# A change to a kernel

A Trainium2 kernel in raw Bass. Each change is traced through the code before it is run; then its result is given, and at the end why.

## The inputs

From the reference program:

~~~python
kernel_name = 'mk_cond_seq_d4_seqx_r8_f13a5c'
~~~

The reference program's inputs, by name, type and shape:

~~~text
x: float32 [2, 512, 144]
cond_1152: float32 [2, 144]
L0_cond_Wq: float32 [144, 144]
L0_cond_Wk: float32 [144, 144]
L0_cond_Wv: float32 [144, 144]
L0_cond_Wp: float32 [144, 144]
L0_cond_bp: float32 [144]
L0_cond_W1: float32 [144, 576]
L0_cond_b1: float32 [576]
L0_cond_W2: float32 [576, 144]
L0_cond_b2: float32 [144]
L0_cond_Wa: float32 [144, 864]
L0_cond_ba: float32 [864]
L1_cond_w_qkv: float32 [144, 432]
L1_cond_b_qkv: float32 [432]
L1_cond_w_proj: float32 [144, 144]
L1_cond_b_proj: float32 [144]
L1_cond_w_fc1: float32 [144, 576]
L1_cond_b_fc1: float32 [576]
L1_cond_w_fc2: float32 [576, 144]
L1_cond_b_fc2: float32 [144]
L1_cond_w_ada: float32 [144, 864]
L1_cond_b_ada: float32 [864]
L2_cond_W_qkv: float32 [144, 432]
L2_cond_b_qkv: float32 [432]
L2_cond_W_proj: float32 [144, 144]
L2_cond_b_proj: float32 [144]
L2_cond_W_fc1: float32 [144, 576]
L2_cond_b_fc1: float32 [576]
L2_cond_W_fc2: float32 [576, 144]
L2_cond_b_fc2: float32 [144]
L2_cond_W_ada: float32 [144, 864]
L2_cond_b_ada: float32 [864]
L3_cond_ln1_w: float32 [144]
L3_cond_ln1_b: float32 [144]
L3_cond_wq: float32 [144, 144]
L3_cond_wk: float32 [144, 144]
L3_cond_wv: float32 [144, 144]
L3_cond_wo: float32 [144, 144]
L3_cond_wo_b: float32 [144]
L3_cond_ln2_w: float32 [144]
L3_cond_ln2_b: float32 [144]
L3_cond_fc1_w: float32 [144, 576]
L3_cond_fc1_b: float32 [576]
L3_cond_fc2_w: float32 [576, 144]
L3_cond_fc2_b: float32 [144]
L3_cond_ada_w: float32 [144, 864]
L3_cond_ada_b: float32 [864]
~~~

## The kernel

This version passes the check below. Parts that the changes do not touch are left out, as marked.

~~~python
from contextlib import ExitStack
import concourse.bass as bass
from concourse import mybir
F32 = mybir.dt.float32
F32R = mybir.dt.float32r
BF16 = mybir.dt.bfloat16
ACT = mybir.ActivationFunctionType
ALU = mybir.AluOpType
AX_X = mybir.AxisListType.X
P = 128
LAYERS = 4
B, T, D = 2, 512, 144
HEADS = 16
HD = D // HEADS
HID = 4 * D
TT = T // P
QUAD = 4
GROUPS = HEADS // QUAD
DREM = D - P
REM = 3 * DREM + 2
SROWS = 3 * HD
MROW = SROWS
PADD = 32
SUM = 2 * HD
HT = -(-HID // P)
HLAST = HID - (HT - 1) * P
AT = {"copy": 1, "recip0": 2, "recip1": 2, "norm0": 3, "proj0": 4, "recip2": 3, "recip3": 4, "norm1": 5, "proj1": 6,
      "xhat": 8, "spread": 9, "w1": 10, "w20": 13, "w21": 14, "next_xhat": 16, "entry": 17, "stack": 29}
ENTRY = (1, 2, 3, 4, 8, 9, 10, 11, 6, 7)
GG0 = (6, 7, 8, 9, 11, 10, 13)
MOD, GATES = (1, 3, 5), (2, 4, 6, 8)
FIRST_LEAD = 10
SHIFT_AFTER = 1
PACE = (1, 0, 1, 0, 1, 0, 1, 1, 0, 1, 2, 2, 1, 2, 2, 1, 1, 1, 1, 1, 1, 1, 1, 1, 1, 1, 1, 1, 1, 1, 1, 1)
FIRST_PACE = (1, 1, 1, 2) + (1,) * 28
UNITS = [(l, b, g) for l in range(LAYERS) for b in range(B) for g in range(GROUPS)]
QUARTERS = TT * len(UNITS)
EPS = (1e-6, 1e-6, 1e-6, 1e-5)
MLP_FUNC = (ACT.Silu, ACT.Gelu_apprx_tanh, ACT.Gelu_apprx_tanh, ACT.Gelu)
NEG = -1e30
MODS = 4
NC = 8 + MODS * B
NR = 2 * GROUPS * P + D + HID
SCALE = HD ** -0.5
class Step:
    def __init__(self, kind, a, bj, n, l=0, b=0, half=0, side=0, gg=0, p=0, u=0, t=0, e=None, m=None):
        self.kind, self.a, self.bj, self.n = kind, a, bj, n
        self.l, self.b, self.half = l, b, half
        self.side, self.gg, self.p = side, gg, p
        self.u, self.t, self.e, self.m = u, t, e, m
def make_plan():
# ... lines 52 to 55 left out
    def add(kind, a=0, bb=0, **k):
        plan.append(Step(kind, jobs["a"], jobs["b"], made.get(kind, 0), **k))
        jobs["a"] += a
        jobs["b"] += bb
        made[kind] = made.get(kind, 0) + 1
        if kind == "split":
            side = "split_k" if k["side"] else "split_q"
            made[side] = made.get(side, 0) + 1
    def chain(l, b):
        at = {}
        def put(key, kind, **k):
            at.setdefault(AT[key], []).append((kind, k))
# ... lines 68 to 88 left out
    def entry(l, b):
        at = {0: [("spread", dict(bb=2, l=l, b=b, half=0))]}
        for i, side in enumerate((0, 1) * GROUPS):
            at.setdefault(ENTRY[i], []).append(("qk", dict(bb=1, l=l, b=b, side=side, gg=i // 2)))
            at.setdefault(ENTRY[i] + 1, []).append(("split", dict(b=b, side=side, gg=i // 2)))
        for p in range(2):
            at.setdefault(ENTRY[8 + p], []).append(("v", dict(bb=1, l=l, b=b, p=p)))
        return at
    def place(first, pieces):
        for h, steps in pieces.items():
            dense.setdefault(first + h, []).extend(steps)
    dense = {}
    add("stats", b=0)
    add("mod", l=0)
    add("stack", l=0)
    add("xhat", l=0, b=0, half=0)
    first = entry(0, 0)
    for h in sorted(first):
        if h <= ENTRY[3] + 1:
            for kind, k in first[h]:
                add(kind, **k)
        else:
            dense.setdefault(h - ENTRY[3] - 10, []).extend(first[h])
    for l in range(1, LAYERS):
        dense.setdefault(MOD[l - 1] - FIRST_LEAD, []).append(("mod", dict(l=l)))
    for l in range(LAYERS):
        dense.setdefault(GATES[l] - FIRST_LEAD, []).append(("gates", dict(a=1, l=l)))
    place(-3, {0: [("stats", dict(b=1))]})
    place(1, {0: [("xhat", dict(l=0, b=1, half=0)), ("stack", dict(l=1))]})
    place(2, entry(0, 1))
    for l in range(LAYERS):
        for b in range(B):
            own = 8 * GROUPS * (B * l + b)
            place(own + 17, {0: [("copy", dict(b=b, gg=0))], GG0[0]: [("shuffle", dict(gg=0))]})
            for p in range(TT):
                place(own + 17, {GG0[1 + p]: [("recip", dict(p=p))]})
                if p % 2:
# ... lines 126 to 155 left out
        if e is not None and h in exps_last:
            add("exp", **exps)
    return plan
def span(l, tile):
    return P * tile if l == 0 else 0
def program(nc, A, out):
    plan = make_plan()
    ctx = ExitStack()
    with ctx:
        def sb(name, shape, dt=F32):
            return ctx.enter_context(nc.sbuf_tensor(name, shape, dt))
        def sem(name):
            return ctx.enter_context(nc.semaphore(name))
        X = sb("X", [P, B * TT, D])
        w_qk = sb("w_qk", [P, 2, 2, GROUPS, P])
        w_v = sb("w_v", [P, LAYERS, D])
        w_1 = sb("w_1", [P, 2, HID])
        raw_r = sb("raw_r", [REM, NR])
        w_r = sb("w_r", [REM, 2, NR], F32R)
        w_2 = sb("w_2", [P, LAYERS, HT, D])
        w_p = sb("w_p", [P, LAYERS, 2, D])
        cB = sb("cB", [P, B, D])
        sB = sb("sB", [P, B, D + 1])
# ... lines 179 to 182 left out
        sTb = sb("sTb", [P, B, P])
        sRb = sb("sRb", [P, B, P])
        mod = sb("mod", [P, LAYERS, MODS, B])
# ... lines 186 to 195 left out
        half = sb("half", [P, TT])
# ... lines 197 to 200 left out
        V = sb("V", [P, B, TT, HEADS, PADD])
        probs = sb("probs", [P, 2 * QUAD, T])
        NM = MODS * (D + 1)
        flat = probs[:, :, :].rearrange("p a b -> p (a b)")
        adaT = flat[:, 0:LAYERS * NM].rearrange("p (l n) -> p l n", l=LAYERS)
        ada = flat[:, LAYERS * NM:LAYERS * (NM + 2 * D)].rearrange("p (l n) -> p l n", l=LAYERS)
        prod1 = flat[:, LAYERS * (NM + 2 * D):LAYERS * (NM + 2 * D) + NM]
        part = sb("part", [P, 2, T], F32R)
        full = sb("full", [P, 2, T])
        nmr = sb("nmr", [P, TT])
        mx = sb("mx", [P, TT, QUAD])
        mrow = sb("mrow", [P, TT, P], BF16)
        ctxS = sb("ctxS", [P, T])
        ctxN = sb("ctxN", [P, 2, T])
        flat = ctxN[:, :, :].rearrange("p a b -> p (a b)")
        adar = flat[:, 0:2 * D]
        prod0 = flat[:, 2 * D:2 * D + NM]
        sums = sb("sums", [P, T])
        tmp = sb("tmp", [P, TT, D])
        st = sb("st", [P, TT, 6])
        mv = sb("mv", [P, TT, 2])
        ve = sb("ve", [P, TT])
        rstd = sb("rstd", [P, TT])
        XE = 180
# ... lines 225 to 227 left out
        hrnd = sb("hrnd", [REM, T], F32R)
        hrem = sb("hrem", [REM, T], F32R)
        hid = sb("hid", [P, HT, T])
        adaT3 = hid[:, :, :].rearrange("p a b -> p (a b)")[0:3 * DREM, 0:LAYERS * NM].rearrange(
            "p (l n) -> p l n", l=LAYERS)
        ringA = ctx.enter_context(nc.psum_tensor("ringA", [P, 2, 2, T], F32))
        ringB = ctx.enter_context(nc.psum_tensor("ringB", [P, 3, T], F32))
        ctxP = ctx.enter_context(nc.psum_tensor("ctxP", [P, T], F32))
# ... lines 236 to 240 left out
        ada_in = [sem(f"ada_in{l}") for l in range(LAYERS)]
        gate_in = sem("gate_in")
        prod_ok = sem("prod_ok")
        prod_used = sem("prod_used")
        cleared = sem("cleared")
        consts_ok = sem("consts_ok")
        pool_ops = sem("pool_ops")
        dve_ops = sem("dve_ops")
        silu_c = sem("silu_c")
        silu_b = sem("silu_b")
        mod_ok = sem("mod_ok")
        w_rounded = sem("w_rounded")
        w_ok = sem("w_ok")
        a_ready, a_free = sem("a_ready"), sem("a_free")
# ... lines 255 to 261 left out
        mrow_ok = sem("mrow_ok")
        pv_done = sem("pv_done")
        ctx_free = sem("ctx_free")
        norm_ok = sem("norm_ok")
        stats_ok = sem("stats_ok")
        rstd_ok = sem("rstd_ok")
        xhat_ok = sem("xhat_ok")
# ... lines 269 to 284 left out
        gates_done = max(s.a + 1 for s in plan if s.kind == "gates")
# ... lines 286 to 289 left out
        n_ada = [0] * LAYERS
        n_raw = [0]
        n_gate = [0]
        n_c = [0]
        n_small = [0]
        block = ctx.enter_context(nc.Block())
        def load(eng, semaphore, dst, src, counter, i=0):
            eng.dma_start(dst, src).then_inc(semaphore, 16)
            counter[i] += 16
        def load_qkr(eng, l):
            if l >= 2:
                eng.wait_ge(b_ready, qk_done[l - 2, B - 1])
            if l > 0:
                eng.wait_ge(w_ok, l)
            load(eng, raw_in, raw_r[:, :], A["w_r"][l], n_raw)
            load(eng, w_in[l], w_qk[:, l % 2, :, :, :].rearrange("p s g c -> p (s g c)"), A["w_qk"][l], n_w, l)
        def load_w1(eng, l):
            if l >= 2:
                eng.wait_ge(b_ready, w1_done[l - 2, B - 1])
            load(eng, w_in[l], w_1[:, l % 2, :], A["w_1"][l], n_w, l)
        def load_rest(eng, l):
            load(eng, w_in[l], w_v[:, l, :], A["w_v"][l], n_w, l)
            load(eng, w_in[l], w_p[:, l, :, :], A["w_p"][l], n_w, l)
            load(eng, w_in[l], w_2[:, l, :, :], A["w_2"][l], n_w, l)
        def load_ada(eng, l):
            load(eng, ada_in[l], adaT[:, l, :], A["adaT_main"][l], n_ada, l)
            load(eng, ada_in[l], adaT3[:, l, :], A["adaT_rem"][l], n_ada, l)
        @block.sync
        def _(sp):
            x_v = A["x"].rearrange("b (t p) d -> p (b t) d", p=P)
            load_ada(sp, 0)
            sp.dma_start(X[:, :, :], x_v).then_inc(x_in, 16)
            load_qkr(sp, 0)
            for l in range(1, LAYERS):
                load_ada(sp, l)
            load(sp, gate_in, ada, A["ada_main"], n_gate)
            load(sp, gate_in, adar, A["ada_rem"], n_gate)
            load_rest(sp, 0)
            load_w1(sp, 0)
            def apart(what, u):
                l, b, g = UNITS[u]
                src, dst, sems, side = (Qs, Qz, qz_in, 0) if what == "q" else (Ks, Kz, kz_in, 1)
                sp.wait_ge(qk_ok, qk_job[l, b, side, g].n + 1)
                if u < 2:
                    sp.wait_ge(apart_zero, 1)
                elif what == "q":
                    sp.wait_ge(a_ready, scores_before[4 * (u - 2) + 3])
                else:
                    sp.wait_ge(b_ready, exps_before[4 * (u - 2) + 3])
                for j in range(QUAD):
                    rows = slice(PADD * j, PADD * (j + 1))
                    sp.dma_start(dst[rows, u % 2, j, :].bitcast(F32),
                                 src[rows, b, g, :].bitcast(F32)).then_inc(sems[u % 2], 16)
            requested = projected = stacked = 0
            moved = {"q": 0, "k": 0}
            split, used = {"q": 0, "k": 0}, {"q": 0, "k": 0}
            for s in plan:
                if s.kind == "split":
                    split["qk"[s.side]] += 1
                elif s.kind == "max" and s.m % TT == TT - 1 and s.p == 1:
                    used["q"] += 1
                elif s.kind == "exp" and s.e is not None and s.e % TT == TT - 1 and s.p == 1:
                    used["k"] += 1
                for what in "qk":
                    while moved[what] < min(split[what], used[what] + 2):
                        apart(what, moved[what])
                        moved[what] += 1
                if s.kind == "stack" and s.l + 1 < LAYERS and s.l < 1:
                    load_qkr(sp, s.l + 1)
                    load_w1(sp, s.l + 1)
                    for l in range(1, LAYERS):
                        load_rest(sp, l)
                    requested = 2
                projected += s.kind == "qk" and s.b == B - 1 and s.gg == GROUPS - 1 and s.side == 1
                stacked += s.kind == "stack"
                if 2 <= requested < min(projected + 2, stacked + 1, LAYERS):
                    load_qkr(sp, requested)
                    requested += 1
                if s.kind == "w1" and s.b == B - 1 and s.p == HT - 1 and s.l + 2 < LAYERS:
                    load_w1(sp, s.l + 2)
            out_v = out.rearrange("b (t p) d -> p (b t) d", p=P)
            half_batch = TT // 2
            for i in range(2 * B):
                tiles = slice(i * half_batch, (i + 1) * half_batch)
                sp.wait_ge(x_done, i + 1)
                sp.dma_start(out_v[:, tiles, :], X[:, tiles, :]).then_inc(stored, 16)
            sp.wait_ge(stored, 2 * B * 16)
        @block.scalar
        def _(act):
# ... lines 379 to 384 left out
            load(act, small_in, modr[3 * DREM:REM, :, :, :].rearrange("p a b c -> p (a b c)"),
                 A["modones"], n_small)
            act.wait_ge(c_in, n_c[0])
            nc.scalar.activation(sB[:, :, 0:D], cB[:, :, :], ACT.Silu).then_inc(silu_c, 1)
            nc.scalar.activation(sT[:, :], cT[:, :], ACT.Silu).then_inc(silu_c, 1)
            nc.scalar.activation(sR[:, :], cR[:, :], ACT.Silu).then_inc(silu_c, 1)
            for s in plan:
                if s.kind == "exp" and s.e is not None:
# ... lines 393 to 396 left out
                    for i in range(2):
                        job = s.bj + i
                        j = 2 * s.p + i
                        act.wait_ge(b_ready, job + 1)
                        if s.e < 2 and j == 0:
                            act.wait_ge(a_ready, gates_done)
                            act.wait_ge(mod_ok, LAYERS)
                        if s.e >= 2:
                            act.wait_ge(pv_done, s.e - 1)
                        nc.scalar.activation(probs[:, QUAD * (s.e % 2) + j, q0:T],
                                             ringB[:, job % 3, q0 - base:T - base],
                                             ACT.Exp, scale=SCALE).then_inc(b_free, 1)
                elif s.kind == "spread":
                    v0 = 2 * s.half
                    act.wait_ge(mod_ok, s.l + 1)
                    act.wait_ge(b_ready, s.bj + 1)
                    if s.n >= 1:
                        act.wait_ge(hrem_ok, s.n)
                    for to in (yrem, hrnd):
                        last = nc.scalar.activation(to[:, :], ringB[0:REM, s.bj % 3, :], ACT.Identity,
                                                    scale=modr[:, s.l, v0 + 1, s.b:s.b + 1],
                                                    bias=modr[:, s.l, v0, s.b:s.b + 1])
                    last.then_inc(b_free, 1)
                    act.wait_ge(b_ready, s.bj + 2)
                    nc.scalar.activation(hmain[:, :], ringB[:, (s.bj + 1) % 3, :], ACT.Identity,
                                         scale=mod[:, s.l, v0 + 1, s.b:s.b + 1],
                                         bias=mod[:, s.l, v0, s.b:s.b + 1]).then_inc(b_free, 1)
                elif s.kind == "stack":
                    act.wait_ge(raw_in, 16 * (s.l + 1))
                    if s.l >= 2:
                        act.wait_ge(b_ready, w1_done[s.l - 2, B - 1])
                    nc.scalar.activation(w_r[:, s.l % 2, :], raw_r[:, :], ACT.Copy).then_inc(w_rounded, 1)
                elif s.kind == "qk":
                    act.wait_ge(b_ready, s.bj + 1)
                    if s.n >= 2:
                        act.wait_ge(qk_ok, s.n - 1)
                    nc.scalar.activation(part[:, s.n % 2, :], ringB[:, s.bj % 3, :], ACT.Copy)
                    nc.scalar.activation(full[:, s.n % 2, :], ringB[:, s.bj % 3, :], ACT.Copy).then_inc(b_free, 1)
                elif s.kind == "xhat":
                    act.wait_ge(nmr_ok, s.n + 1)
                    if s.n >= 1:
                        act.wait_ge(b_ready, ln_steps[s.n - 1].bj + 2)
                    for tt in range(TT):
                        last = nc.scalar.activation(xe[:, tt, 0:P], X[:, s.b * TT + tt, 0:P], ACT.Identity,
                                                    scale=rstd[:, tt:tt + 1], bias=nmr[:, tt:tt + 1])
                    last.then_inc(xmain_ok, 1)
                elif s.kind == "v":
                    act.wait_ge(b_ready, s.bj + 1)
                    if s.n == 0:
                        act.wait_ge(cleared, 1)
                    for k in range(2):
                        tt = 2 * s.p + k
# ... lines 449 to 456 left out
                elif s.kind == "w1":
                    rows = P if s.p < HT - 1 else HLAST
                    act.wait_ge(b_ready, s.bj + 1)
                    nc.scalar.activation(hid[0:rows, s.p, :], ringB[0:rows, s.bj % 3, :],
                                         MLP_FUNC[s.l]).then_inc(b_free, 1)
        @block.gpsimd
        def _(pool):
            done = [0]
            def then(ins):
                done[0] += 1
                return ins.then_inc(pool_ops, 1)
            def settled():
                pool.wait_ge(pool_ops, done[0])
            then(nc.gpsimd.memset(half[:, :], -0.5))
            then(nc.gpsimd.memset(sB[:, :, D:D + 1], 1.0))
            then(nc.gpsimd.memset(xe[:, :, D + 2 * DREM:XE], 0.0))
            for m in (ident, identb, maskS, maskT):
                then(nc.gpsimd.memset(m[:, :], 0.0))
            settled()
            for m in (ident, identb):
                then(nc.gpsimd.affine_select(out=m[:, :], in_=m[:, :], compare_op=ALU.not_equal, fill=1.0,
                                             base=0, pattern=[[-1, P]], channel_multiplier=1))
            then(nc.gpsimd.affine_select(out=maskS[:, :], in_=maskS[:, :], compare_op=ALU.is_ge, fill=NEG,
                                         base=0, pattern=[[-1, P]], channel_multiplier=1))
            then(nc.gpsimd.affine_select(out=maskT[:, :], in_=maskT[:, :], compare_op=ALU.is_ge, fill=NEG,
                                         base=0, pattern=[[1, P]], channel_multiplier=-1))
            settled()
            nc.gpsimd.memset(hid[HLAST:HLAST + 1, HT - 1, :], 1.0).then_inc(consts_ok, 1)
            pool.wait_ge(consts_ok, 1)
            def products(l):
                pool.wait_ge(ada_in[l], n_ada[l])
                for b in range(B):
                    if l:
                        pool.wait_ge(prod_used, B * (l - 1) + b + 1)
                    s_b = sB[:, b, :].rearrange("p (a k) -> p a k", a=1).broadcast_to([P, MODS, D + 1])
                    nc.gpsimd.tensor_tensor((prod0, prod1)[b].rearrange("p (v k) -> p v k", v=MODS),
                                            adaT[:, l, :].rearrange("p (v k) -> p v k", v=MODS), s_b,
                                            ALU.mult).then_inc(prod_ok, 1)
            def power(s):
                pool.wait_ge(stats_ok, s.n + 1)
                if s.n >= 1:
                    pool.wait_ge(xhat_ok, s.n)
                    pool.wait_ge(xmain_ok, s.n)
                nc.gpsimd.tensor_tensor(rstd[:, :], ve[:, :], half[:, :], ALU.pow).then_inc(rstd_ok, 1)
            pool.wait_ge(silu_c, 3)
            products(0)
            power(plan_xhat[0])
            then(nc.gpsimd.memset(V[:, :, :, :, HD:PADD], 0.0))
            then(nc.gpsimd.memset(V[:, :, :, :, 0:HD], 0.0))
            settled()
            for b in range(B):
                for sx in range(2):
                    v = V[:, b, :, :, SUM + sx:SUM + sx + 1].rearrange("p t (g s j) c -> p s (t g) (j c)", g=2, s=2)
                    then(nc.gpsimd.memset(v[:, sx], 1.0))
            settled()
            nc.gpsimd.memset(mrow[:, :, :], 0.0).then_inc(cleared, 1)
            then(nc.gpsimd.memset(Qz[:, :, :, :].bitcast(F32), 0.0))
            nc.gpsimd.memset(Kz[:, :, :, :].bitcast(F32), 0.0).then_inc(apart_zero, 1)
            for s in plan:
                if s.kind == "xhat" and s.n >= 1:
                    power(s)
                elif s.kind == "mod" and s.l >= 1:
                    products(s.l)
        @block.vector
        def _(dve):
            done = [0]
            def then(ins):
                done[0] += 1
                return ins.then_inc(dve_ops, 1)
            def settled():
                dve.wait_ge(dve_ops, done[0])
            dve.wait_ge(silu_c, 3)
            dve.wait_ge(consts_ok, 1)
            dve.wait_ge(small_in, n_small[0])
            then(nc.vector.tensor_scalar(sR[:, :], sR[:, :], consts[:, 4:5], consts[:, 5:6], ALU.mult, ALU.add))
# ... lines 532 to 535 left out
            def modulation(s):
                dve.wait_ge(ada_in[s.l], n_ada[s.l])
                for b in range(B):
                    for i, buf in enumerate((ctxS, sums)):
                        n = 2 * (D + 1)
                        s_b = sB[0:3 * DREM, b, :].rearrange("p (a k) -> p a k", a=1).broadcast_to(
                            [3 * DREM, 2, D + 1])
                        then(nc.vector.tensor_tensor(
                            buf[0:3 * DREM, 0:n].rearrange("p (v k) -> p v k", v=2),
                            adaT3[:, s.l, i * n:(i + 1) * n].rearrange("p (v k) -> p v k", v=2), s_b, ALU.mult))
                        shares[i] = done[0]
                    for i, buf in enumerate((ctxS, sums)):
                        dve.wait_ge(dve_ops, shares[i])
                        then(nc.vector.tensor_reduce(
                            modr[0:3 * DREM, s.l, 2 * i:2 * i + 2, b],
                            buf[0:3 * DREM, 0:n].rearrange("p (v k) -> p v k", v=2), AX_X, ALU.add))
                    dve.wait_ge(prod_ok, B * s.l + b + 1)
                    nc.vector.tensor_reduce(
                        mod[:, s.l, :, b], (prod0, prod1)[b].rearrange("p (v k) -> p v k", v=MODS),
                        AX_X, ALU.add).then_inc(prod_used, 1)
                    settled()
                dve.wait_ge(prod_used, B * (s.l + 1))
# ... lines 558 to 562 left out
                if s.l == LAYERS - 1:
# ... lines 564 to 570 left out
                    settled()
                nc.vector.memset(spare[:, s.l:s.l + 1], 0.0).then_inc(mod_ok, 1)
            def statistics(b, tiles):
                for tt in tiles:
                    then(nc.vector.bn_stats(st[:, tt, :], X[:, b * TT + tt, :]))
            def aggregate(tiles):
                for tt in tiles:
                    then(nc.vector.bn_aggr(mv[:, tt, :], st[:, tt, :]))
            def variances(l):
                nc.vector.tensor_scalar(ve[:, :], mv[:, :, 1], EPS[l], None, ALU.add).then_inc(stats_ok, 1)
# ... lines 581 to 596 left out
            def residual(s, h):
# ... lines 598 to 614 left out
                if last_use:
                    add.then_inc(x_done, 1)
                    return
                then(add)
                added[0] = done[0]
                if s.p == 1:
                    dve.wait_ge(dve_ops, first)
                    aggregate((0, 1))
                    dve.wait_ge(dve_ops, added[0])
                    statistics(s.b, tiles)
                    settled()
# ... lines 626 to 629 left out
            added = [0]
            shuffled = [0]
            inverted = [0]
            copies = 0
            norms = 0
            for s in plan:
                if s.kind == "stats":
# ... lines 637 to 646 left out
                elif s.kind == "gates":
                    dve.wait_ge(a_ready, s.a + 1)
                    to = gate[:, s.l, :, :, :].rearrange("p h b d -> p (h b d)")
                    then(nc.vector.tensor_copy(to[:, 0:3 * D], ringA[:, s.a % 2, 0, 0:3 * D]))
# ... lines 651 to 678 left out
                elif s.kind == "shift":
                    l, b, g = UNITS[s.u]
                    dve.wait_ge(a_ready, s.a + 1)
                    nc.vector.tensor_tensor(Qs[:, b, g, :], ringA[:, s.a % 2, 0, :], Qs[:, b, g, :].bitcast(F32),
                                            ALU.add).then_inc(a_free, 1)
                elif s.kind == "xhat":
                    normalise(s)
                elif s.kind == "spread":
                    dve.wait_ge(b_free, s.bj + 1)
                    nc.vector.scalar_tensor_tensor(out=hrem[:, :], in0=hrnd[:, :].bitcast(F32),
                                                   scalar=consts[0:REM, 2:3], in1=yrem[:, :],
                                                   op0=ALU.mult, op1=ALU.add).then_inc(hrem_ok, 1)
                elif s.kind == "split":
                    dve.wait_ge(b_free, qk_steps[s.n].bj + 1)
                    dst = (Ks if s.side else Qs)[:, s.b, s.gg, :]
                    nc.vector.scalar_tensor_tensor(out=dst, in0=part[:, s.n % 2, :].bitcast(F32),
                                                   scalar=consts[:, s.side:s.side + 1],
                                                   in1=full[:, s.n % 2, :], op0=ALU.mult,
                                                   op1=ALU.add).then_inc(qk_ok, 1)
                elif s.kind == "copy":
                    dve.wait_ge(pv_done, 8 * (copies + 1))
                    if norms:
                        dve.wait_ge(norm_ok, norms)
                    nc.vector.tensor_copy(ctxS[:, :], ctxP[:, :]).then_inc(ctx_free, 1)
                    copies += 1
                elif s.kind == "shuffle":
                    dve.wait_ge(ctx_free, copies)
                    mask = [SUM + 1 if HD <= i < 2 * HD or i == SUM + 1 else SUM for i in range(PADD)]
                    then(nc.vector.stream_shuffle(sums[:, :], ctxS[:, :], mask))
                    shuffled[0] = done[0]
                elif s.kind == "recip":
                    cols = slice(s.p * P, (s.p + 1) * P)
                    dve.wait_ge(dve_ops, shuffled[0])
                    then(nc.vector.reciprocal(sums[:, cols], sums[:, cols]))
                    inverted[0] = done[0]
                elif s.kind == "norm":
                    cols = slice(s.p * 2 * P, (s.p + 1) * 2 * P)
                    dve.wait_ge(dve_ops, inverted[0])
                    nc.vector.tensor_tensor(ctxN[:, s.gg, cols], ctxS[:, cols], sums[:, cols],
                                            ALU.mult).then_inc(norm_ok, 1)
                    norms += 1
                elif s.kind == "proj":
# ... lines 721 to 724 left out
        def _(pe):
            def mm(out_, lhsT, rhs, start, stop):
                return nc.tensor.matmul(out_, lhsT, rhs, start=start, stop=stop)
            def claim_a(job):
                if job >= 2:
                    pe.wait_ge(a_free, job - 1)
            def claim_b(job):
                if job >= 3:
                    pe.wait_ge(b_free, job - 2)
            C_V = 2 * GROUPS * P
            C_1 = C_V + D
            def weights(s):
                pe.wait_ge(w_ok, s.l + 1)
                pe.wait_ge(w_in[s.l], n_w[s.l])
            pe.wait_ge(silu_b, 1)
            pe.wait_ge(silu_c, 3)
            for s in plan:
                if s.kind == "gates":
                    claim_a(s.a)
                    pe.wait_ge(gate_in, n_gate[0])
                    rows = slice(PADD * s.l, PADD * s.l + DREM + 1)
                    for h in range(2):
                        for b in range(B):
                            k, at = divmod(h * B + b, 3)
                            o = ringA[:, s.a % 2, k, at * D:(at + 1) * D]
                            mm(o, sTb[:, b, :], ada[:, s.l, h * D:(h + 1) * D], True, False)
                            last = mm(o, sRb[rows, b, :], adar[rows, h * D:(h + 1) * D], False, True)
                    last.then_inc(a_ready, 1)
                elif s.kind == "shift":
                    claim_a(s.a)
                    pe.wait_ge(mrow_ok, s.u + 1)
                    for qt in range(TT):
                        last = mm(ringA[:, s.a % 2, 0, qt * P:(qt + 1) * P], mrow[:, qt, :], identb[:, :], True, True)
                    last.then_inc(a_ready, 1)
                elif s.kind == "exp":
                    def score_t(i):
# ... lines 761 to 768 left out
                        if kt == 0 and j == 0:
                            pe.wait_ge(a_free, shift_job[unit] + 1)
                            pe.wait_ge(kz_in[unit % 2], 16 * QUAD * (unit // 2 + 1))
                        last = mm(ringB[:, job % 3, 0:T - base], Kz[:, unit % 2, j, kt * P:(kt + 1) * P],
                                  Qs[:, b, g, base:T], True, l > 0)
# ... lines 774 to 777 left out
                    def weigh():
# ... lines 779 to 781 left out
                        q0 = span(l, kt)
                        pe.wait_ge(b_free, exps_before[e])
                        if kt == 0 and g == 0:
                            pe.wait_ge(b_free, v_done[l, b])
                        if kt == 0 and g % 2 == 0 and e >= 8:
                            pe.wait_ge(ctx_free, e // 8)
                        for j in range(QUAD):
                            last = mm(ctxP[PADD * j:PADD * (j + 1), q0:T], V[:, b, kt, QUAD * g + j, :],
                                      probs[:, QUAD * (e % 2) + j, q0:T], g % 2 == 0 and kt == 0,
                                      g % 2 == 1 and kt == TT - 1)
                        last.then_inc(pv_done, 1)
                    if s.e is not None:
                        score_t(0)
# ... lines 795 to 798 left out
                elif s.kind == "max":
# ... lines 800 to 804 left out
                    if qt == 0 and s.p == 0:
                        pe.wait_ge(qk_ok, qk_job[l, b, 1, g].n + 1)
                        pe.wait_ge(qz_in[unit % 2], 16 * QUAD * (unit // 2 + 1))
                    for i in range(2):
                        j = 2 * s.p + i
# ... lines 810 to 837 left out
                elif s.kind == "qk":
# ... lines 839 to 844 left out
                    at = (GROUPS * s.side + s.gg) * P
                    mm(ringB[:, s.bj % 3, :], w_r[:, s.l % 2, at:at + P], hrem[:, :], False, True).then_inc(b_ready, 1)
                elif s.kind == "v":
                    claim_b(s.bj)
# ... lines 849 to 854 left out
                elif s.kind == "w1":
                    ln = ln_job[s.l, s.b, 1]
                    weights(s)
                    pe.wait_ge(b_free, ln.bj + 2)
                    pe.wait_ge(hrem_ok, ln.n + 1)
                    m = s.p
                    rows = P if m < HT - 1 else HLAST
# ... lines 862 to 865 left out
                    last.then_inc(b_ready, 1)
                elif s.kind == "w2":
                    claim_a(s.a)
                    pe.wait_ge(b_free, w1_done[s.l, s.b])
                    for i in range(2):
                        tt = 2 * s.p + i
                        o = ringA[:, s.a % 2, 0, i * D:(i + 1) * D]
                        for k in range(HT):
                            rows = P if k < HT - 1 else HLAST + 1
                            last = mm(o, hid[0:rows, k, tt * P:(tt + 1) * P], w_2[0:rows, s.l, k, :],
                                      k == 0, k == HT - 1)
                    last.then_inc(a_ready, 1)
def kernel(**inputs):
    import numpy as np
    import concourse.bacc as bacc
    from concourse.bass_utils import run_bass_kernel_spmd as run
    I = {name: np.asarray(a) for name, a in inputs.items()}
# ... lines 883 to 894 left out
    def stack(w):
        s = np.zeros((w.shape[0], HEADS, PADD), w.dtype)
        s[:, :, 0:SROWS] = np.tile(w.reshape(-1, HEADS, HD), (1, 1, 3))
        return s.reshape(-1, HEADS * PADD)
    w_qk = np.stack([np.concatenate([stack(a[0:P, 0:D]), stack(a[0:P, D:2 * D])], 1) for a in qkv])
# ... lines 900 to 908 left out
    w_1 = np.stack([w[0:P] for w in w1])
    w_2 = np.zeros((LAYERS, P, HT, D), np.float32)
    w_p = np.zeros((LAYERS, P, 2, D), np.float32)
    both = [np.concatenate([a, v[None]], 0).reshape(D + 1, 6, D) for a, v in zip(wa, ba)]
    adaT = np.stack([a[:, [0, 1, 3, 4]].transpose(2, 1, 0).reshape(D, MODS * (D + 1)) for a in both])
    gates = np.stack([a[:, [2, 5]].reshape(D + 1, 2 * D) for a in both], 1)
    ada_rem = np.zeros((P, 2 * D), np.float32)
    c_rem = np.zeros((P, B), np.float32)
    for l in range(LAYERS):
# ... lines 918 to 923 left out
            at = PADD * j + HD * (g % 2)
            w_p[l, at:at + HD, g // 2] = wp[l][h * HD:(h + 1) * HD]
        w_p[l, SUM, 0] = bp[l]
        ada_rem[PADD * l:PADD * l + DREM + 1] = gates[P:, l]
        c_rem[PADD * l:PADD * l + DREM] = I["cond_1152"].T[P:D]
    ln = np.stack([I["L3_cond_ln1_b"], I["L3_cond_ln1_w"], I["L3_cond_ln2_b"], I["L3_cond_ln2_w"]], 1)
    ln_rem = np.concatenate([ln[P:D]] * 3 + [np.zeros((2, 4), np.float32)], 0)
# ... lines 931 to 944 left out
    arrays, args = {}, {}
    for name, a in {"x": I["x"], "c_main": I["cond_1152"].T[0:P], "c_rem": c_rem, "ln_main": ln[0:P],
                    "ln_rem": ln_rem, "w_qk": w_qk, "w_r": w_r, "w_v": w_v, "w_1": w_1, "w_2": w_2, "w_p": w_p,
                    "ada_main": gates[0:P], "ada_rem": ada_rem, "adaT_main": adaT[:, 0:P],
                    "adaT_rem": np.concatenate([adaT[:, P:]] * 3, 1), "c": I["cond_1152"], "consts": consts,
                    "modones": modones.reshape(2, LAYERS * MODS * B)}.items():
        a = np.ascontiguousarray(a)
        arrays[f"in_{name}"] = a
        args[name] = nc.dram_tensor(f"in_{name}", a.shape, mybir.dt.from_np(a.dtype), kind="ExternalInput").ap()
    out = nc.dram_tensor("out_x", (B, T, D), F32, kind="ExternalOutput").ap()
# ... lines 955 to 957 left out
~~~

## The check

Each version is built for the chip and then run in the instruction-level simulator with its race detector on. The run must end, and the outputs must be finite and agree with the reference within bounds. A version can fail by a data race, a semaphore race, a deadlock, NaN or inf, wrong values, a read of memory that it has not written, or a refusal by the build. The simulator fills memory that was never written with NaN and refuses most reads of bytes that still belong to an earlier tile.

## Change 1, to the kernel above

~~~diff
--- before.py
+++ after.py
@@ -27,8 +27,8 @@
 AT = {"copy": 1, "recip0": 2, "recip1": 2, "norm0": 3, "proj0": 4, "recip2": 3, "recip3": 4, "norm1": 5, "proj1": 6,
       "xhat": 8, "spread": 9, "w1": 10, "w20": 13, "w21": 14, "next_xhat": 16, "entry": 17, "stack": 29}
 ENTRY = (1, 2, 3, 4, 8, 9, 10, 11, 6, 7)
-GG0 = (6, 7, 8, 9, 11, 10, 13)
-MOD, GATES = (1, 3, 5), (2, 4, 6, 8)
+GG0 = (0, 7, 8, 9, 11, 10, 13)
+MOD, GATES, STACK1 = (6, 10, 14), (8, 12, 16, 20), 30
 FIRST_LEAD = 10
 SHIFT_AFTER = 1
 PACE = (1, 0, 1, 0, 1, 0, 1, 1, 0, 1, 2, 2, 1, 2, 2, 1, 1, 1, 1, 1, 1, 1, 1, 1, 1, 1, 1, 1, 1, 1, 1, 1)
@@ -100,8 +100,8 @@
     dense = {}
     add("stats", b=0)
     add("mod", l=0)
+    add("xhat", l=0, b=0, half=0)
     add("stack", l=0)
-    add("xhat", l=0, b=0, half=0)
     first = entry(0, 0)
     for h in sorted(first):
         if h <= ENTRY[3] + 1:
@@ -110,16 +110,18 @@
         else:
             dense.setdefault(h - ENTRY[3] - 10, []).extend(first[h])
     for l in range(1, LAYERS):
-        dense.setdefault(MOD[l - 1] - FIRST_LEAD, []).append(("mod", dict(l=l)))
+        dense.setdefault(MOD[l - 1], []).append(("mod", dict(l=l)))
     for l in range(LAYERS):
-        dense.setdefault(GATES[l] - FIRST_LEAD, []).append(("gates", dict(a=1, l=l)))
+        dense.setdefault(GATES[l], []).append(("gates", dict(a=1, l=l)))
     place(-3, {0: [("stats", dict(b=1))]})
-    place(1, {0: [("xhat", dict(l=0, b=1, half=0)), ("stack", dict(l=1))]})
+    place(1, {0: [("xhat", dict(l=0, b=1, half=0))]})
+    place(STACK1, {0: [("stack", dict(l=1))]})
     place(2, entry(0, 1))
     for l in range(LAYERS):
         for b in range(B):
             own = 8 * GROUPS * (B * l + b)
-            place(own + 17, {0: [("copy", dict(b=b, gg=0))], GG0[0]: [("shuffle", dict(gg=0))]})
+            place(own + 17, {0: [("copy", dict(b=b, gg=0))]})
+            place(own + 17, {GG0[0]: [("shuffle", dict(gg=0))]})
             for p in range(TT):
                 place(own + 17, {GG0[1 + p]: [("recip", dict(p=p))]})
                 if p % 2:
@@ -201,10 +203,8 @@
         V = sb("V", [P, B, TT, HEADS, PADD])
         probs = sb("probs", [P, 2 * QUAD, T])
         NM = MODS * (D + 1)
-        flat = probs[:, :, :].rearrange("p a b -> p (a b)")
-        adaT = flat[:, 0:LAYERS * NM].rearrange("p (l n) -> p l n", l=LAYERS)
-        ada = flat[:, LAYERS * NM:LAYERS * (NM + 2 * D)].rearrange("p (l n) -> p l n", l=LAYERS)
-        prod1 = flat[:, LAYERS * (NM + 2 * D):LAYERS * (NM + 2 * D) + NM]
+        tmp_flat = sb("tmp", [P, NM])
+        tmp = tmp_flat[:, 0:TT * D].rearrange("p (t d) -> p t d", d=D)
         part = sb("part", [P, 2, T], F32R)
         full = sb("full", [P, 2, T])
         nmr = sb("nmr", [P, TT])
@@ -214,9 +214,8 @@
         ctxN = sb("ctxN", [P, 2, T])
         flat = ctxN[:, :, :].rearrange("p a b -> p (a b)")
         adar = flat[:, 0:2 * D]
-        prod0 = flat[:, 2 * D:2 * D + NM]
+        prods = (flat[:, 2 * D:2 * D + NM], tmp_flat[:, :])
         sums = sb("sums", [P, T])
-        tmp = sb("tmp", [P, TT, D])
         st = sb("st", [P, TT, 6])
         mv = sb("mv", [P, TT, 2])
         ve = sb("ve", [P, TT])
@@ -228,8 +227,11 @@
         hrnd = sb("hrnd", [REM, T], F32R)
         hrem = sb("hrem", [REM, T], F32R)
         hid = sb("hid", [P, HT, T])
-        adaT3 = hid[:, :, :].rearrange("p a b -> p (a b)")[0:3 * DREM, 0:LAYERS * NM].rearrange(
-            "p (l n) -> p l n", l=LAYERS)
+        adaT = hid[:, :, :].rearrange("p a b -> p (a b)")[:, 0:LAYERS * NM].rearrange("p (l n) -> p l n", l=LAYERS)
+        adaT3 = [(probs[:, :, :] if l == 0 else w_2[:, l, :, :]).rearrange("p a b -> p (a b)")[0:3 * DREM, 0:NM]
+                 for l in range(LAYERS)]
+        gates_w = [w_1[:, 1, 0:2 * D]] + [
+            w_qk[:, 1, :, :, :].rearrange("p a b c -> p (a b c)")[:, i * 2 * D:(i + 1) * 2 * D] for i in range(3)]
         ringA = ctx.enter_context(nc.psum_tensor("ringA", [P, 2, 2, T], F32))
         ringB = ctx.enter_context(nc.psum_tensor("ringB", [P, 3, T], F32))
         ctxP = ctx.enter_context(nc.psum_tensor("ctxP", [P, T], F32))
@@ -241,6 +243,7 @@
         ada_in = [sem(f"ada_in{l}") for l in range(LAYERS)]
         gate_in = sem("gate_in")
         prod_ok = sem("prod_ok")
+        ones_ok = sem("ones_ok")
         prod_used = sem("prod_used")
         cleared = sem("cleared")
         consts_ok = sem("consts_ok")
@@ -262,6 +265,7 @@
         mrow_ok = sem("mrow_ok")
         pv_done = sem("pv_done")
         ctx_free = sem("ctx_free")
+        sums_ok = sem("sums_ok")
         norm_ok = sem("norm_ok")
         stats_ok = sem("stats_ok")
         rstd_ok = sem("rstd_ok")
@@ -313,7 +317,7 @@
             load(eng, w_in[l], w_2[:, l, :, :], A["w_2"][l], n_w, l)
         def load_ada(eng, l):
             load(eng, ada_in[l], adaT[:, l, :], A["adaT_main"][l], n_ada, l)
-            load(eng, ada_in[l], adaT3[:, l, :], A["adaT_rem"][l], n_ada, l)
+            load(eng, ada_in[l], adaT3[l], A["adaT_rem"][l], n_ada, l)
         @block.sync
         def _(sp):
             x_v = A["x"].rearrange("b (t p) d -> p (b t) d", p=P)
@@ -322,7 +326,8 @@
             load_qkr(sp, 0)
             for l in range(1, LAYERS):
                 load_ada(sp, l)
-            load(sp, gate_in, ada, A["ada_main"], n_gate)
+            for l in range(LAYERS):
+                load(sp, gate_in, gates_w[l], A["ada_main"][l], n_gate)
             load(sp, gate_in, adar, A["ada_rem"], n_gate)
             load_rest(sp, 0)
             load_w1(sp, 0)
@@ -354,12 +359,14 @@
                     while moved[what] < min(split[what], used[what] + 2):
                         apart(what, moved[what])
                         moved[what] += 1
-                if s.kind == "stack" and s.l + 1 < LAYERS and s.l < 1:
-                    load_qkr(sp, s.l + 1)
-                    load_w1(sp, s.l + 1)
+                if s.kind == "gates" and s.l == LAYERS - 1:
+                    sp.wait_ge(a_ready, gates_done)
+                    load_qkr(sp, 1)
+                    load_w1(sp, 1)
+                    requested = 2
                     for l in range(1, LAYERS):
+                        sp.wait_ge(mod_ok, l + 1)
                         load_rest(sp, l)
-                    requested = 2
                 projected += s.kind == "qk" and s.b == B - 1 and s.gg == GROUPS - 1 and s.side == 1
                 stacked += s.kind == "stack"
                 if 2 <= requested < min(projected + 2, stacked + 1, LAYERS):
@@ -399,8 +406,7 @@
                         j = 2 * s.p + i
                         act.wait_ge(b_ready, job + 1)
                         if s.e < 2 and j == 0:
-                            act.wait_ge(a_ready, gates_done)
-                            act.wait_ge(mod_ok, LAYERS)
+                            act.wait_ge(mod_ok, 1)
                         if s.e >= 2:
                             act.wait_ge(pv_done, s.e - 1)
                         nc.scalar.activation(probs[:, QUAD * (s.e % 2) + j, q0:T],
@@ -432,6 +438,13 @@
                         act.wait_ge(qk_ok, s.n - 1)
                     nc.scalar.activation(part[:, s.n % 2, :], ringB[:, s.bj % 3, :], ACT.Copy)
                     nc.scalar.activation(full[:, s.n % 2, :], ringB[:, s.bj % 3, :], ACT.Copy).then_inc(b_free, 1)
+                elif s.kind == "copy":
+                    act.wait_ge(pv_done, 8 * (s.n + 1))
+                    if s.n:
+                        act.wait_ge(norm_ok, 2 * s.n)
+                    if s.n == 0:
+                        act.wait_ge(mod_ok, LAYERS)
+                    nc.scalar.activation(ctxS[:, :], ctxP[:, :], ACT.Copy).then_inc(ctx_free, 1)
                 elif s.kind == "xhat":
                     act.wait_ge(nmr_ok, s.n + 1)
                     if s.n >= 1:
@@ -457,6 +470,8 @@
                 elif s.kind == "w1":
                     rows = P if s.p < HT - 1 else HLAST
                     act.wait_ge(b_ready, s.bj + 1)
+                    if s.n == 0:
+                        act.wait_ge(ones_ok, 1)
                     nc.scalar.activation(hid[0:rows, s.p, :], ringB[0:rows, s.bj % 3, :],
                                          MLP_FUNC[s.l]).then_inc(b_free, 1)
         @block.gpsimd
@@ -468,7 +483,6 @@
             def settled():
                 pool.wait_ge(pool_ops, done[0])
             then(nc.gpsimd.memset(half[:, :], -0.5))
-            then(nc.gpsimd.memset(sB[:, :, D:D + 1], 1.0))
             then(nc.gpsimd.memset(xe[:, :, D + 2 * DREM:XE], 0.0))
             for m in (ident, identb, maskS, maskT):
                 then(nc.gpsimd.memset(m[:, :], 0.0))
@@ -481,7 +495,7 @@
             then(nc.gpsimd.affine_select(out=maskT[:, :], in_=maskT[:, :], compare_op=ALU.is_ge, fill=NEG,
                                          base=0, pattern=[[1, P]], channel_multiplier=-1))
             settled()
-            nc.gpsimd.memset(hid[HLAST:HLAST + 1, HT - 1, :], 1.0).then_inc(consts_ok, 1)
+            nc.gpsimd.memset(sB[:, :, D:D + 1], 1.0).then_inc(consts_ok, 1)
             pool.wait_ge(consts_ok, 1)
             def products(l):
                 pool.wait_ge(ada_in[l], n_ada[l])
@@ -489,7 +503,7 @@
                     if l:
                         pool.wait_ge(prod_used, B * (l - 1) + b + 1)
                     s_b = sB[:, b, :].rearrange("p (a k) -> p a k", a=1).broadcast_to([P, MODS, D + 1])
-                    nc.gpsimd.tensor_tensor((prod0, prod1)[b].rearrange("p (v k) -> p v k", v=MODS),
+                    nc.gpsimd.tensor_tensor(prods[b].rearrange("p (v k) -> p v k", v=MODS),
                                             adaT[:, l, :].rearrange("p (v k) -> p v k", v=MODS), s_b,
                                             ALU.mult).then_inc(prod_ok, 1)
             def power(s):
@@ -517,6 +531,9 @@
                     power(s)
                 elif s.kind == "mod" and s.l >= 1:
                     products(s.l)
+                    if s.l == LAYERS - 1:
+                        pool.wait_ge(prod_ok, B * LAYERS)
+                        nc.gpsimd.memset(hid[HLAST:HLAST + 1, HT - 1, :], 1.0).then_inc(ones_ok, 1)
         @block.vector
         def _(dve):
             done = [0]
@@ -542,7 +559,7 @@
                             [3 * DREM, 2, D + 1])
                         then(nc.vector.tensor_tensor(
                             buf[0:3 * DREM, 0:n].rearrange("p (v k) -> p v k", v=2),
-                            adaT3[:, s.l, i * n:(i + 1) * n].rearrange("p (v k) -> p v k", v=2), s_b, ALU.mult))
+                            adaT3[s.l][:, i * n:(i + 1) * n].rearrange("p (v k) -> p v k", v=2), s_b, ALU.mult))
                         shares[i] = done[0]
                     for i, buf in enumerate((ctxS, sums)):
                         dve.wait_ge(dve_ops, shares[i])
@@ -551,7 +568,7 @@
                             buf[0:3 * DREM, 0:n].rearrange("p (v k) -> p v k", v=2), AX_X, ALU.add))
                     dve.wait_ge(prod_ok, B * s.l + b + 1)
                     nc.vector.tensor_reduce(
-                        mod[:, s.l, :, b], (prod0, prod1)[b].rearrange("p (v k) -> p v k", v=MODS),
+                        mod[:, s.l, :, b], prods[b].rearrange("p (v k) -> p v k", v=MODS),
                         AX_X, ALU.add).then_inc(prod_used, 1)
                     settled()
                 dve.wait_ge(prod_used, B * (s.l + 1))
@@ -630,7 +647,6 @@
             added = [0]
             shuffled = [0]
             inverted = [0]
-            copies = 0
             norms = 0
             for s in plan:
                 if s.kind == "stats":
@@ -695,25 +711,22 @@
                                                    scalar=consts[:, s.side:s.side + 1],
                                                    in1=full[:, s.n % 2, :], op0=ALU.mult,
                                                    op1=ALU.add).then_inc(qk_ok, 1)
-                elif s.kind == "copy":
-                    dve.wait_ge(pv_done, 8 * (copies + 1))
+                elif s.kind == "shuffle":
+                    dve.wait_ge(pv_done, 8 * (s.n + 1))
                     if norms:
                         dve.wait_ge(norm_ok, norms)
-                    nc.vector.tensor_copy(ctxS[:, :], ctxP[:, :]).then_inc(ctx_free, 1)
-                    copies += 1
-                elif s.kind == "shuffle":
-                    dve.wait_ge(ctx_free, copies)
                     mask = [SUM + 1 if HD <= i < 2 * HD or i == SUM + 1 else SUM for i in range(PADD)]
-                    then(nc.vector.stream_shuffle(sums[:, :], ctxS[:, :], mask))
-                    shuffled[0] = done[0]
+                    nc.vector.stream_shuffle(sums[:, :], ctxP[:, :], mask).then_inc(sums_ok, 1)
+                    shuffled[0] = s.n + 1
                 elif s.kind == "recip":
                     cols = slice(s.p * P, (s.p + 1) * P)
-                    dve.wait_ge(dve_ops, shuffled[0])
+                    dve.wait_ge(sums_ok, shuffled[0])
                     then(nc.vector.reciprocal(sums[:, cols], sums[:, cols]))
                     inverted[0] = done[0]
                 elif s.kind == "norm":
                     cols = slice(s.p * 2 * P, (s.p + 1) * 2 * P)
                     dve.wait_ge(dve_ops, inverted[0])
+                    dve.wait_ge(ctx_free, shuffled[0])
                     nc.vector.tensor_tensor(ctxN[:, s.gg, cols], ctxS[:, cols], sums[:, cols],
                                             ALU.mult).then_inc(norm_ok, 1)
                     norms += 1
@@ -747,7 +760,7 @@
                         for b in range(B):
                             k, at = divmod(h * B + b, 3)
                             o = ringA[:, s.a % 2, k, at * D:(at + 1) * D]
-                            mm(o, sTb[:, b, :], ada[:, s.l, h * D:(h + 1) * D], True, False)
+                            mm(o, sTb[:, b, :], gates_w[s.l][:, h * D:(h + 1) * D], True, False)
                             last = mm(o, sRb[rows, b, :], adar[rows, h * D:(h + 1) * D], False, True)
                     last.then_inc(a_ready, 1)
                 elif s.kind == "shift":
@@ -785,6 +798,7 @@
                             pe.wait_ge(b_free, v_done[l, b])
                         if kt == 0 and g % 2 == 0 and e >= 8:
                             pe.wait_ge(ctx_free, e // 8)
+                            pe.wait_ge(sums_ok, e // 8)
                         for j in range(QUAD):
                             last = mm(ctxP[PADD * j:PADD * (j + 1), q0:T], V[:, b, kt, QUAD * g + j, :],
                                       probs[:, QUAD * (e % 2) + j, q0:T], g % 2 == 0 and kt == 0,
@@ -866,6 +880,7 @@
                     last.then_inc(b_ready, 1)
                 elif s.kind == "w2":
                     claim_a(s.a)
+                    pe.wait_ge(ones_ok, 1)
                     pe.wait_ge(b_free, w1_done[s.l, s.b])
                     for i in range(2):
                         tt = 2 * s.p + i
@@ -911,7 +926,7 @@
     w_p = np.zeros((LAYERS, P, 2, D), np.float32)
     both = [np.concatenate([a, v[None]], 0).reshape(D + 1, 6, D) for a, v in zip(wa, ba)]
     adaT = np.stack([a[:, [0, 1, 3, 4]].transpose(2, 1, 0).reshape(D, MODS * (D + 1)) for a in both])
-    gates = np.stack([a[:, [2, 5]].reshape(D + 1, 2 * D) for a in both], 1)
+    gates = np.stack([a[:, [2, 5]].reshape(D + 1, 2 * D) for a in both])
     ada_rem = np.zeros((P, 2 * D), np.float32)
     c_rem = np.zeros((P, B), np.float32)
     for l in range(LAYERS):
@@ -924,7 +939,7 @@
             at = PADD * j + HD * (g % 2)
             w_p[l, at:at + HD, g // 2] = wp[l][h * HD:(h + 1) * HD]
         w_p[l, SUM, 0] = bp[l]
-        ada_rem[PADD * l:PADD * l + DREM + 1] = gates[P:, l]
+        ada_rem[PADD * l:PADD * l + DREM + 1] = gates[l, P:]
         c_rem[PADD * l:PADD * l + DREM] = I["cond_1152"].T[P:D]
     ln = np.stack([I["L3_cond_ln1_b"], I["L3_cond_ln1_w"], I["L3_cond_ln2_b"], I["L3_cond_ln2_w"]], 1)
     ln_rem = np.concatenate([ln[P:D]] * 3 + [np.zeros((2, 4), np.float32)], 0)
@@ -945,7 +960,7 @@
     arrays, args = {}, {}
     for name, a in {"x": I["x"], "c_main": I["cond_1152"].T[0:P], "c_rem": c_rem, "ln_main": ln[0:P],
                     "ln_rem": ln_rem, "w_qk": w_qk, "w_r": w_r, "w_v": w_v, "w_1": w_1, "w_2": w_2, "w_p": w_p,
-                    "ada_main": gates[0:P], "ada_rem": ada_rem, "adaT_main": adaT[:, 0:P],
+                    "ada_main": gates[:, 0:P], "ada_rem": ada_rem, "adaT_main": adaT[:, 0:P],
                     "adaT_rem": np.concatenate([adaT[:, P:]] * 3, 1), "c": I["cond_1152"], "consts": consts,
                     "modones": modones.reshape(2, LAYERS * MODS * B)}.items():
         a = np.ascontiguousarray(a)
~~~

### Trace

1. Hunks in the diff's order.
- Constants: `GG0[0]` 6→0; `MOD`, `GATES` move to 6/10/14 and 8/12/16/20; `STACK1` = 30.
- Plan: first `xhat` before first `stack`; `stack` l=1 at step 30; `copy` and `shuffle` both at own+17.
- Buffers: `tmp` becomes a view of `tmp_flat` [P,580]; `prods` lie in `ctxN` and `tmp_flat`; `adaT` in `hid`; `adaT3` in `probs` (l=0) or `w_2[:, l]`; `gates_w` in `w_1[:,1]` and `w_qk[:,1]`.
- Semaphores `ones_ok` and `sums_ok` are new.
- Sync: five gate loads; layer 1's `load_qkr` and `load_w1` and the `load_rest` of layers 1..3 issue at the last `gates` step.
- Scalar: `exp` waits only for `mod_ok` 1; new `copy` branch; `w1` waits for `ones_ok`.
- Pool: ones columns of `sB` move under `consts_ok`; ones row of `hid` moves after the last products.
- Vector: `copy` goes; `shuffle` reads `ctxP`; `norm` waits for `ctx_free`.
- Tensor: gates read `gates_w`; the PV claim also waits for `sums_ok`; `w2` waits for `ones_ok`.
- Host: `gates` is indexed [layer, row, col].

2. Sizes. NM = 4·145 = 580. `hid` has 5·512 = 2560 columns; `adaT` takes 2320. One layer of `w_2` holds 5·144 = 720, enough for 580. `w_qk[:,1]` holds 2·4·128 = 1024, enough for 3·288 = 864. `w_1[:,1]` holds 576, enough for 288. `tmp` needs 576 of 580 columns. Growth is 16 bytes a partition. Host slices match: `gates[:, 0:P][l]` is [128,288] and `gates[l, P:]` is 17 rows.

3. `adaT` in `hid`: could the ones row or an MLP result overwrite it before it is read? The row is `hid[64:65, 4, :]`, columns 2048–2559, and layer 3 of `adaT` spans 1740–2319, so they overlap. Pool runs `products(3)`, then `pool.wait_ge(prod_ok, B * LAYERS)`, value 8, which all eight multiplies must reach. Then the memset raises `ones_ok`. The first `w1` on Scalar has `act.wait_ge(ones_ok, 1)`, and the later ones follow on that queue. The last tile writes rows 0–63 only, so row 64 keeps its ones. `w2` waits for `ones_ok` too.

4. `adaT3`. Layer 0 occupies `probs` rows 0–47, columns 0–579, reaching slots 0 and 1. The first exp writes slot 0 after `act.wait_ge(mod_ok, 1)`, which follows modulation 0. For l ≥ 1, `load_rest` overwrites `w_2[:, l]` after `sp.wait_ge(mod_ok, l + 1)`: 2, 3, 4. Modulation had itself waited for `ada_in[l]`, so the two DMAs are ordered as well.

5. `gates_w`. Tensor waits for `gate_in` at 5·16 = 80, the full count. `load_qkr(1)` and `load_w1(1)` overwrite the regions after `sp.wait_ge(a_ready, gates_done)`. `a_ready` rises with Tensor's jobs, which complete in issue order, so every gate matmul has read by then.

6. Can Sync block for ever at the last `gates` step? Tensor must reach plan step 20 first. The Qz/Kz transfers which earlier plan steps enable were issued in earlier Sync iterations. The `mod_ok` waits up to 4 need the mods at steps 6, 10 and 14. `ada_in` loads issue before the loop. `stack` l=1 at step 30 waits for `raw_in` 32, issued at step 20. With `requested` = 2 at that point, the later condition `min(projected + 2, stacked + 1, LAYERS)` goes on from there. No printed wait points backwards.

7. Product buffers. `prods[1]` shares bytes with `tmp`. Pool writes them behind `prod_used`; Vector reduces them, then waits for `prod_used` = 2(l+1). Layer 3 is done at step 14; the printed residual uses follow the first projection, after step 17. `normalise` and much of `residual` are left out, so another early use of `tmp` cannot be judged. `prods[0]` and `adar` lie in `ctxN`. Norms on Vector come from step 27 on, after its own `gates` steps, the last waiting for that job's `a_ready` at step 20. Both aliases are finished by then.

8. `sB` ones. The memset now raises `consts_ok`, Pool waits for it before `products(0)`, and Vector waits for it before use. The preceding `settled()` still covers the other constants. Scalar writes only columns 0:D, a disjoint range.

9. Removed Vector copy. Its waits were `pv_done` 8(n+1) and `norm_ok`. Scalar now has `pv_done` 8(s.n+1) and `norm_ok` 2·s.n, with two norms per copy. For n=0 it adds `mod_ok` 4, because modulation uses `ctxS` as scratch. Vector's `shuffle` waits for `pv_done` and for `norm_ok` at `norms`. `recip` waits for `sums_ok`, `norm` for `ctx_free` ≥ n+1. For n=0: 8, then 1 and 1; for n=5: 48, then 6 and 6; the last, n=15: 128, then 16 and 16.

10. Does the next PV group overwrite `ctxP` before both readers end? At e = 8, Tensor waits for `ctx_free` 1 and `sums_ok` 1; at e = 120, 15 and 15. Both reads are covered.

11. Could Scalar's blocking `copy` stop Tensor from reaching the eighth PV? At `copy` Scalar has freed all ringB jobs before it in the plan. The next exp claims jobs bj and bj+1, needing frees of bj−3 and bj−2. If no other ringB job stands between, those precede the copy. The ordering inside a step and the place of `weigh` are partly left out, so no cycle can be shown.

12. `ctxP` is one bank, read by Scalar (`ACT.Copy`) and Vector (`stream_shuffle`) after the same `pv_done` value, with nothing between them. The Trainium skill's PSUM page says two engines on one bank and quadrant at once collide, reads against reads included. That is a real hazard on silicon. Is it a failure of this check? Both accesses are reads of finished data, so neither alters what the other should see; a race in memory order needs a write. Whether the simulator reports concurrent reads of a bank is not settled by any printed line. This stays open as the main risk.

13. Legality. The Vector engine page's tier table gives `STREAM_SHUFFLE` a 1× rate on PSUM, so a PSUM source is admissible; its output is SBUF. Scalar reads PSUM and writes fp32 SBUF. Pool touches no PSUM. The modulation operands all start at partition 0.

14. Weighing. The aliases traced above have an ordering line: `prod_ok` 8, `prod_used`, `mod_ok` l+1, `gates_done`, `ones_ok`. The riskiest new access is the shuffle's read of `ctxP` beside Scalar's copy; against writes it is closed by `pe.wait_ge(sums_ok, e // 8)`, while the read-read overlap stays unordered and may be reported as a bank conflict. The forecast is a pass, with that conflict as the runner-up.

Verdict before the run: it passes the check (chance of passing: 64 in 100).

### Result

The version failed with a data race.

~~~text
PsumBankConflict: PSUM bank conflict (core 0): DVE READ(ctxP) and the earlier Activation READ(ctxP) both use PSUM bank 7, partitions 0-31, and nothing orders them: the earlier instruction is Activation instruction #126 and engine DVE is only synchronized with Activation instructions through #122.
Prior Instruction I-736 : ACT Activation wait:S[mod_ok]>=4 out=[dt.float32@ctxS_set:[[512, 128], [1, 512]]] in=[dt.float32@ctxP_set:[[512, 128], [1, 512]], 0, 1, 0] func=ActivationFunctionType.Copy  update:S[ctx_free]++1
Current Instruction I-3190 : DVE StreamShuffle wait:S[pv_done]>=8 out=[dt.float32@sums_set:[[512, 128], [1, 512]]] in=[dt.float32@ctxP_set:[[512, 128], [1, 512]]] mask=(18, 18, 18, 18, 18, 18, 18, 18, 18, 19, 19, 19, 19, 19, 19, 19, 19, 19, 18, 19, 18, 18, 18, 18, 18, 18, 18, 18, 18, 18, 18, 18)  update:S[sums_ok]++1
~~~

## Trying a fix

Step 12 found it. I-736 is Scalar's ACT.Copy, Activation #126; I-3190 is Vector's shuffle, synchronized only through #122. Both read ctxP, bank 7, after pv_done 8. The shuffle must also wait for ctx_free s.n + 1: its plan step follows the copy, so no wait points backwards.

~~~diff
--- before.py
+++ after.py
@@ -714,4 +714,5 @@
                 elif s.kind == "shuffle":
                     dve.wait_ge(pv_done, 8 * (s.n + 1))
+                    dve.wait_ge(ctx_free, s.n + 1)
                     if norms:
                         dve.wait_ge(norm_ok, norms)
~~~

Copy n raises ctx_free to n+1, so shuffle n starts only after that read; Tensor's next group still waits for ctx_free and sums_ok. Copy n needs norm_ok 2n, raised by earlier Vector steps, so the new wait should close no cycle. The risk left is a later fault which the first one hid, such as tmp in left-out lines or a ring order behind Scalar's blocking copy. A pass is likely. Chance of passing: 77 in 100.

The patched version failed with a data race.

~~~text
RaceCondition: Serialization hazard (Pool instruction with Q7 core 0 writing SBUF partitions 64-79 then Pool instruction with Q7 core 4 writing SBUF partitions 64-79): the earlier instruction is Pool instruction #36 and engine Pool is only synchronized with Pool instructions through #35 when the current instruction issues; two Q7 cores both reading, or both writing, the same 16 SBUF partitions at the same time can corrupt data and hang the Pool engine (seen on trn2 hardware). Make the Pool engine wait for the earlier instruction's completion before it issues the current one.
Earlier instruction:
I-2842 :  PL Memset wait:S[prod_ok]>=8 out=[dt.float32@hid_set+165888:[[2560, 1], [1, 512]]] mode=Const constant=1065353216  update:S[ones_ok]++1
Current instruction:
[cut]
~~~

### A second try, on top of the first

The bank conflict is no longer reported, so the first patch holds that far; the message now shown names another fault of the change. Pool instruction #36, I-2842, is the ones memset of hid[64:65], moved behind products(3). Cores are counted from the start partition, so core 0 writes partitions 64-79. Its wait prod_ok 8 synchronizes Pool through #35, but Pool does not wait for #36 itself. The next Pool instruction starts at partition 0 and gives 64-79 to core 4. The message is cut there; by the plan it is likely the next power(s), whose stats_ok, xhat_ok and xmain_ok waits do not cover the memset. Before the change, consts_ok 1 was awaited right after it. Pool must now wait for ones_ok 1. The other printed Pool operands start at partition 0.

~~~diff
--- before.py
+++ after.py
@@ -535,4 +535,5 @@
                         pool.wait_ge(prod_ok, B * LAYERS)
                         nc.gpsimd.memset(hid[HLAST:HLAST + 1, HT - 1, :], 1.0).then_inc(ones_ok, 1)
+                        pool.wait_ge(ones_ok, 1)
         @block.vector
         def _(dve):
~~~

The wait directly follows the memset that raises ones_ok to 1, its only increment, so every later Pool instruction starts after core 0 has finished with 64-79. The memset depends only on prod_ok 8, already met, so the wait cannot close a cycle. The risk left is a further hidden fault in later layers: tmp shared with prods[1] in left-out lines, or the reloads of w_qk and w_2. A pass is more likely than not. Chance of passing: 80 in 100.

The patched version passed the check.

The pass confirms both waits together: the run of the first patch no longer reported the bank conflict, and the second hunk ran only on top of the first. It does not confirm a chip, where the patched version was not run. The patch cures both faults and keeps the copy on Scalar and the shuffle's read of `ctxP`. It gives up the overlap of those two reads, and `norm`'s and the PV claim's `ctx_free` waits become redundant. The first try's statement that the shuffle's plan step follows the copy can be read in the printed lines for `gg=0` alone; for `gg=1` it rests on left-out lines and on the pass.

## Why change 1 failed

The deciding rule is in the Trainium skill's PSUM page: two engines on one bank and quadrant must not overlap, reads against reads included. Before the change only Vector read `ctxP`; that single reader was the protection. The page measured Scalar-read with Vector-read raising `PSUM_COLLISION` with mostly wrong data, so an overlap harms a chip too (this kernel there: not run).

The second fault has its own rule: Pool's queue order does not hold one Q7 core back for another. The Trainium skill's GPSIMD page says that a core starts the next instruction once its own share is done.

The trace in hindsight. Step 12 found the pair and the page's rule, but its "so neither alters what the other should see" is false: by that page, colliding readers mostly get wrong data. It left open whether the check reports such a pair, and the check does. Step 14 then made the conflict "the runner-up" to a pass. Step 9 recounted the waits correctly but did not ask whether the two readers wait for each other.

The second fault was missed. Step 3 followed the ones row of `hid` back to the products and on to `w1` and `w2`, but not to Pool's own next instruction. Step 8 saw that Pool's wait for `consts_ok` now belongs to the `sB` memset, but not that the memset that starts at partition 64 has none after it.

To carry over. When a change lets a second engine access the same quadrant of a PSUM bank, look for an order between the two accesses, direct or through another engine; a shared wait on the producer does not order them, and two reads collide as well.
